# A change to a kernel

A Trainium2 kernel in raw Bass. Each change is traced through the code before it is run; then its result is given, and at the end why.

## The inputs

From the reference program:

~~~python
kernel_name = 'mk_lm_tower_d1_tok_ids768_r4_d7879d'
~~~

The reference program's inputs, by name, type and shape:

~~~text
x: int32 [8, 256]
L0_tok_emb_table: float32 [50257, 64]
L0_tok_spos0: float32 [3, 64]
L0_tok_spos1: float32 [3, 64]
L0_attn_gamma_in: float32 [192]
L0_attn_beta_in: float32 [192]
L0_attn_W_in: float32 [192, 768]
L0_attn_conv_w: float32 [384, 3]
L0_attn_conv_b: float32 [384]
L0_attn_x_proj_w: float32 [2, 384, 44]
L0_attn_dt_w: float32 [2, 12, 384]
L0_attn_dt_b: float32 [2, 384]
L0_attn_A_log: float32 [2, 384, 16]
L0_attn_D_skip: float32 [2, 384]
L0_attn_merge_w: float32 [2]
L0_attn_gamma_out: float32 [384]
L0_attn_beta_out: float32 [384]
L0_attn_W_out: float32 [384, 192]
L0_ffn_router_w: float32 [8, 192]
L0_ffn_probe_w: float32 [24, 192]
L0_ffn_router_emb: float32 [8, 24]
L0_ffn_fatigue: float32 [8]
L0_ffn_energy: float32 [8]
L0_ffn_w_fast1: float32 [8, 192, 768]
L0_ffn_w_slow1: float32 [8, 192, 768]
L0_ffn_h_fast1: float32 [8, 192, 768]
L0_ffn_m_gate1: float32 [8]
L0_ffn_b1: float32 [8, 768]
L0_ffn_w_fast2: float32 [8, 768, 192]
L0_ffn_w_slow2: float32 [8, 768, 192]
L0_ffn_h_fast2: float32 [8, 768, 192]
L0_ffn_m_gate2: float32 [8]
L0_ffn_b2: float32 [8, 192]
~~~

## The kernel

This version passes the check below. Parts that the changes do not touch are left out, as marked.

~~~python
import concourse.bass as bass
from concourse import mybir
from contextlib import ExitStack
FP32 = mybir.dt.float32
BF16 = mybir.dt.bfloat16
I32 = mybir.dt.int32
U32 = mybir.dt.uint32
ALU = mybir.AluOpType
ACT = mybir.ActivationFunctionType
AX = mybir.AxisListType
P = 128
BATCH, SEQ = 8, 256
TOK = BATCH * SEQ
TILES = TOK // P
SUB = 64
NPOS = 3
C = 192
KT, KC = 2, C // 2
DI = 384
DB = DI // P
NS = 16
RANK = 12
GT = 512
NG = TOK // GT
TG = GT // P
SG = GT // SEQ
PAIR = 2
UG = 2 * (NS // PAIR)
NU = NG * UG
IG = UG * DB
ITEMS = NG * IG
E, H = 8, 768
EACH = NU // E
HB = H // P
SEL = 2 * NPOS
STATES, C_BUFS = 4, 3
SP = 3
DR = 24
RC = E + DR + 1 + E
EPS = 1e-5
CH_CONV, CH_CB, CH_DTB, CH_ALOG, CH_D = 0, 3, 4, 6, 38
CH = 40
SHIFT = P.bit_length() - 1
TOP = 2
SLOTS = (TOP * TOK - E) // P + E
AHEAD = 7
HH = H // 2
HP = P // 2
WB = H + HH
WC = WB + HB
GATE_W = DB * GT
SKEW, LINE = 6, 16
DTU_AT = 37856
class Steps:
    def __init__(self, eng, sem, base=0):
        self.eng, self.sem, self.base, self.n = eng, sem, base, 0
    def __call__(self, ins):
        ins.then_inc(self.sem, 1)
        self.n += 1
    def wait(self):
        self.eng.wait_ge(self.sem, self.base + self.n)
    def then(self, ins):
        self(ins)
        self.wait()
def build(nc, tok, emb, spos, pos, chan, w_in, gb_in, xproj, dt_w, gb_out, w_out, merge, w_route, emb_t,
          energy, fatigue, gates12, b1, b2, wf1, ws1, hf1, wf2, ws2, hf2, gates_dram, b_rows, x_rows, y_rows, out):
    ctx = ExitStack()
    with ctx:
        def sb(name, shape, dt=FP32):
            return ctx.enter_context(nc.sbuf_tensor(name, shape, dt))
        def sem(name):
            return ctx.enter_context(nc.semaphore(name))
# ... lines 73 to 91 left out
        zeros = sb("zeros", [P, PAIR, SG])
        ones = sb("ones", [P, P])
        iota_e = sb("iota_e", [P, E])
        iota_i = sb("iota_i", [P, E], I32)
        iota_p = sb("iota_p", [P, P])
        iota_pi = sb("iota_pi", [P, P], I32)
        before = sb("before", [P, P])
# ... lines 99 to 123 left out
        ARENA = 44032
# ... lines 125 to 197 left out
        HOT_B, HOT_A = TOP * TILES * P // 2, TOP * TILES * SLOTS
        PART = TOP * TILES // 4
# ... lines 200 to 202 left out
        w1_at = used[0]
        w1 = cut([E, WC])
        used[0] = w1_at + E * KT * H
        w2_at = used[0]
        w2 = cut([E, HB, C])
        slot_x_t = [cut([2, P]) for _ in range(2)]
        x_cur = [cut([2 * P]) for _ in range(2)]
        w1_cur = [cut([WC]), ln_flat[:, KT * H:KT * H + WC]]
        routed = cut([TILES, RC])
        w_out_sb = cut([DB, C])
        rt = {n: cut([TILES, E]) for n in ("a", "b", "logit", "top", "hot0", "hot1", "gate", "f")}
        rt_i = cut([TILES, E], U32)
        rt_sq = cut([TILES, DR])
        tables = used[0]
        rt_1 = {n: sb("rt1_" + n, [P, TILES]) for n in ("n2", "n", "m", "r", "tp", "d", "e", "s", "g0", "g1")}
        w2_flat = w2.rearrange("p a b c -> p (a b c)")
        w1_all = w1.rearrange("p e a -> p (e a)")
        def y_back(g):
            return w2_flat[:, TG * TOP * C * g:TG * TOP * C * (g + 1)].rearrange("p (t c) -> p t c", t=TG)
        LATE, YT = E // 2, 3
        FREE_W1 = (3, 6, 7)
        gate_back = [dt_all[0][0], dt_all[1][0], dt_all[2][0], dt_all[0][1]]
        used[0] = w2_at + LATE * HB * C
        y_t = [cut([DB, GT]) for _ in range(YT)]
        assert used[0] <= w2_at + E * HB * C
        x_g_t = [ln_flat[0:KC, KT * GT * i:KT * GT * (i + 1)].rearrange("p (k t) -> p k t", k=KT) for i in range(2)]
        h_t = [ln_flat[:, H * i:H * (i + 1)].rearrange("p (a b) -> p a b", b=P) for i in range(2)]
        H_BANKS = (0, 4)
        OUT_BANKS, XT_BANKS, R_BANKS = (3, 5), (0, 3), (2, 7)
        gate_t = ln_flat[0:E, 0:TOK]
        by_et = [ln_flat[:, TOK + E * TILES * i:TOK + E * TILES * (i + 1)] for i in range(8)]
        tot, run_tot, offs, not_first = (m.rearrange("p (e t) -> p e t", e=E) for m in by_et[0:4])
        full, hots, *picked = (m.rearrange("p (t e) -> p t e", e=E) for m in by_et[4:8])
        used[0] = tables
        B2_BANKS, B2_AT = (3, 4, 5, 6, 7, 0, 1, 2), P
        where_f, slot_f, place_f = (cut([TOP, TILES]) for _ in range(3))
        where_i, slot_i, place_i = (cut([TOP, TILES], I32) for _ in range(3))
        past = cut([SLOTS, E], parts=1)
        past_n = cut([SLOTS], parts=1)
        slot_expert = cut([SLOTS], I32, parts=1)
        cnt_i, cnt_s = (cut([E], I32) for _ in range(2))
        n_slots, end_slot, base_row = (cut([E]) for _ in range(3))
        held = cut([SLOTS])
        empty = cut([SLOTS])
        empty_s = cut([SLOTS])
        src_2 = cut([SLOTS], I32)
        src_row = cut([SLOTS], I32)
        dst_row = cut([SLOTS], I32)
        x_g = [cut([TG, C]) for _ in range(NG)]
        sum1 = nc.dram_tensor("summed_first", (E, C, H), FP32, kind="Internal").ap()
        sum2 = nc.dram_tensor("summed_second", (E, P, HB, C), FP32, kind="Internal").ap()
        ps = ctx.enter_context(nc.psum_tensor("ps", [P, 8, 512], FP32))
        Y, X_BANK, T_BANK = 0, 3, 7
        y_ps = ps[:, Y:Y + DB, :].rearrange("p a b -> p (a b)")
        s_tok = sem("tokens_loaded")
        s_front = sem("front_loaded")
        s_par = sem("params_loaded")
# ... lines 260 to 264 left out
        s_sel_t = sem("select_weights_t_ready")
        s_mix_ps = sem("mix_product")
        s_emb = sem("embedding_ready")
        s_ln_in = sem("layer_norm_variance_ready")
        s_rstd_in = sem("layer_norm_rstd_ready")
        s_ident = sem("ident_ready")
        s_setup_v = sem("setup_vector")
        v_step = sem("vector_step")
        a_step = sem("scalar_step")
# ... lines 274 to 314 left out
        s_yv = sem("y_left_banks")
        s_added = sem("layer_output_added")
        s_ln2 = sem("expert_norm_variance_ready")
        s_rstd2 = sem("expert_norm_rstd_ready")
# ... lines 319 to 344 left out
        s_counted = sem("counts_read")
        s_acc = sem("accumulator_started")
        s_slow = sem("slow_weights_staged")
        s_slow_w = sem("slow_weights_scaled")
# ... lines 349 to 386 left out
        WIN_LOADS, PAR_LOADS = 9, 25
        MIX_BANKS, SEL_BANK = (7, 5, 6, 7), 4
        DT_BANK = 2
        BY_ACT = (1, 3, 5)
        FIRST_BANKS = (0, 0, 0, 1, 0, 1, 0, 1)
        c_rows = b_rows
        def unit_of(u):
            g, r = divmod(u, UG)
            return g, r // 2, r % 2
        def alone(eng):
            eng.sem_inc(s_passed, 1)
        block = ctx.enter_context(nc.Block())
        @block.sync
        def _(sp):
            sp.dma_start(tok_sb[:], tok).then_inc(s_tok, 16)
            for i in range(2):
                sp.dma_start(pos_sb[:, 2 * i:2 * (i + 1), :], pos).then_inc(s_front, 16)
            sp.wait_ge(s_setup_v, 1)
            rest = P - KC
            loads = [(chan_sb[:], chan), (w_in_a[0:KC], w_in[:, 0, :]), (w_in_a[KC:P], w_in[0:rest, 1, :]),
# ... lines 407 to 424 left out
            for dst, src in loads[:WIN_LOADS]:
                sp.dma_start(dst, src, allow_slow_non_contiguous=True).then_inc(s_win, 16)
            for g in range(NG):
                sp.wait_ge(s_rows[g], 16 * TG)
            for dst, src in loads[WIN_LOADS:]:
                sp.dma_start(dst, src, allow_slow_non_contiguous=True).then_inc(s_par, 16)
            for g in range(NG):
                if g == 0:
# ... lines 433 to 436 left out
            for j in range(HB):
                sp.dma_start(b1_sb[:, :, j], b1[0, :, P * j:P * (j + 1)].rearrange("e p -> p e"), allow_slow_non_contiguous=True).then_inc(s_b1, 16)
            for g in range(NG):
                sp.wait_ge(s_lb, g + 1)
                for d in range(2):
                    sp.dma_start(c_rows[d, NS * g:NS * (g + 1), :], lb[g % 2][96 + NS * d:96 + NS * (d + 1), :]).then_inc(s_c_st[g % 2], 16)
            def load_c(u):
                g, pair, d = unit_of(u)
                first = NS * g + PAIR * pair
                sp.dma_start(c_bc[u % C_BUFS].rearrange("p n t -> p (n t)"),
                             c_rows[d, first:first + PAIR, :].rearrange("(o n) t -> o (n t)", o=1).to_broadcast([P, PAIR * GT])).then_inc(s_c_ld[u % C_BUFS], 16)
# ... lines 448 to 452 left out
            def stage_slow(e):
                if e:
                    sp.wait_ge(s_summed, 32 * e)
                sp.dma_start(stage1, ws1[e]).then_inc(s_slow, 16)
                sp.dma_start(stage2, ws2[e]).then_inc(s_slow, 16)
            def store_sum(e):
                sp.wait_ge(s_hebb, 32 * (e + 1))
                sp.dma_start(sum1[e].rearrange("(k p) h -> p k h", k=KT), stage1).then_inc(s_summed, 16)
                sp.dma_start(sum2[e], stage2).then_inc(s_summed, 16)
# ... lines 462 to 476 left out
            def load_first(e):
                sp.dma_start(w1[:, e, 0:H], sum1[e, 0:P, :]).then_inc(s_w_ld[e], 16)
                for i in range(2):
                    sp.dma_start(w1[HP * i:HP * (i + 1), e, H:WB], sum1[e, P:C, HH * i:HH * (i + 1)]).then_inc(s_w_ld[e], 16)
            def load_second(e):
                sp.dma_start(w2[:, e], sum2[e]).then_inc(s_w_ld[e], 16)
# ... lines 483 to 507 left out
        def _(pool):
# ... lines 509 to 532 left out
            def times_u(g, d):
                pool.wait_ge(s_dtu_ps, TG * (2 * g + d))
                g_.tensor_tensor(dtu, dt_all[g][d], u_all[g], ALU.mult).then_inc(s_dtu, 1)
            def add_weights(e, first, second, added):
                g_.dma_start(stage1, first[e], accum_op=ALU.add).then_inc(added, 16)
                g_.dma_start(stage2, second[e], accum_op=ALU.add).then_inc(added, 16)
            for i in range(ITEMS):
# ... lines 540 to 543 left out
                if blk == 0:
                    pool.wait_ge(s_c_ld[u % C_BUFS], 16 * (u // C_BUFS + 1))
                e, part = divmod(i - 3 * DB, EACH * DB)
                if part == 1 and 0 <= e < E:
                    pool.wait_ge(s_slow_w, e + 1)
                    add_weights(e, wf1, wf2, s_fast)
                if part == 2 * DB + 1 and 0 <= e < E:
                    pool.wait_ge(s_fast, 32 * (e + 1))
                    add_weights(e, hf1, hf2, s_hebb)
                pool.wait_ge(s_scan, i + 1)
                g_.tensor_tensor(state[i % STATES], state[i % STATES], c_bc[u % C_BUFS], ALU.mult).then_inc(s_mul, 1)
            def gather(s):
                g_.indirect_dma_start(out=slot_rows[:, s, :], out_offset=None, in_=x_rows,
                                      in_offset=bass.IndirectOffsetOnAxis(ap=src_row[:, s:s + 1].bitcast(U32), axis=0)).then_inc(s_gather, 16)
            def gathered(end, n):
                pool.wait_ge(s_gather, 16 * end)
                pool.sem_inc(s_slot_in, n)
            def scatter(s):
                g_.indirect_dma_start(out=y_rows, out_offset=bass.IndirectOffsetOnAxis(ap=dst_row[:, s:s + 1].bitcast(U32), axis=0),
                                      in_=slot_rows[:, s, :], in_offset=None).then_inc(s_scatter, 16)
# ... lines 564 to 581 left out
        def _(dve):
# ... lines 583 to 590 left out
            v.memset(zeros[:], 0.0)
            v.memset(ones[:], 1.0).then_inc(s_setup_v, 1)
            def moments(src, t0, n, m, done):
                for t in range(n):
                    st(v.bn_stats(stats[:, t0 + t, :], src(t)))
                st.wait()
                for t in range(n):
                    last = v.bn_aggr(m[:, t0 + t, :], stats[:, t0 + t, :])
                last.then_inc(done, 1)
            def newton(t0, n, m, root):
                var, r, a, b = m[:, t0:t0 + n, 1], root[:, t0:t0 + n], nt1[:, t0:t0 + n], nt2[:, t0:t0 + n]
                st.then(v.tensor_tensor(a, r, r, ALU.mult))
                st.then(v.scalar_tensor_tensor(b, var, EPS, a, ALU.add, ALU.mult))
                st.then(v.tensor_scalar(a, b, -0.5, 1.5, ALU.mult, ALU.add))
                st.then(v.tensor_tensor(r, r, a, ALU.mult))
            def of_group(g):
                return slice(TG * g, TG * (g + 1))
            def embedded(g, cols, src):
                return v.scalar_tensor_tensor(resid[:, of_group(g), cols], src, float(C) ** 0.5, pos_sb[:, :, cols], ALU.mult, ALU.add)
            def select_logits(g):
                dve.wait_ge(s_rows[g], 16 * TG)
                six = rows[:, of_group(g), 0:SEL].rearrange("p t (i k) -> p t i k", k=NPOS)
                st.then(v.tensor_reduce(sel_m[:, of_group(g)], six, AX.X, ALU.max))
                v.tensor_tensor(sel_d[:, of_group(g)], six, sel_m[:, of_group(g)].unsqueeze(3).to_broadcast([P, TG, 2, NPOS]), ALU.subtract).then_inc(s_sel_d, 1)
            def embed_rows(g):
                if g == 0:
                    dve.wait_ge(s_front, 32)
                st(embedded(g, slice(0, SUB), rows[:, of_group(g), :]))
            def select(g):
                dve.wait_ge(s_sel_e, g + 1)
                st.then(v.tensor_reduce(sel_s[:, of_group(g)], sel_e[:, of_group(g)], AX.X, ALU.add))
                st.then(v.reciprocal(sel_r[:, of_group(g)], sel_s[:, of_group(g)]))
                v.tensor_tensor(sel_w[:, of_group(g)], sel_e[:, of_group(g)], sel_r[:, of_group(g)].unsqueeze(3).to_broadcast([P, TG, 2, NPOS]), ALU.mult).then_inc(s_sel_w, 1)
            def embed_mix(g):
                dve.wait_ge(s_mix_ps, g + 1)
                embedded(g, slice(SUB, C), ps[:, MIX_BANKS[g], :].rearrange("p (t c) -> p t c", t=TG)).then_inc(s_emb, 1)
                dve.wait_ge(s_emb, g + 1)
                st.wait()
                moments(lambda t: resid[:, TG * g + t, :], TG * g, TG, mv, s_ln)
            def norm_first(g):
                group = of_group(g)
                dve.wait_ge(s_rstd, g + 1)
                newton(TG * g, TG, mv, rs)
                st.then(v.tensor_tensor(nt1[:, group], rs[:, group], rs[:, group], ALU.mult))
                v.tensor_tensor(mv2[:, group, 1], mv[:, group, 1], nt1[:, group], ALU.mult).then_inc(s_ln_in, 1)
            def norm_rows(g):
                for t in range(TG * g, TG * (g + 1)):
                    last = v.tensor_scalar(ln_in[:, t, :], resid[:, t, :], mv[:, t, 0:1], rs[:, t:t + 1], ALU.subtract, ALU.mult)
                last.then_inc(s_lnin, 1)
            def norm_second(g):
                dve.wait_ge(s_lnin, g + 1)
                dve.wait_ge(s_rstd_in, g + 1)
                newton(TG * g, TG, mv2, rs2)
                dve.sem_inc(s_rs2, 1)
# ... lines 645 to 659 left out
            def convolve(g):
                for blk in range(DB):
# ... lines 662 to 664 left out
                    cv = conv[g % 2][:, blk, :].rearrange("p (s t) -> p s t", t=SEQ)
                    bank = ps[:, 2 + blk, :]
                    xi = bank.rearrange("p (s t) -> p s t", t=SEQ)
                    st.then(v.tensor_scalar(conv[g % 2][:, blk, :], bank, chan_sb[:, blk, 1:2], chan_sb[:, blk, CH_CB:CH_CB + 1],
                                            ALU.mult, ALU.add))
                    st.then(v.scalar_tensor_tensor(cv[:, :, 1:SEQ], xi[:, :, 0:SEQ - 1], chan_sb[:, blk, 0:1],
# ... lines 671 to 708 left out
            def correction(n):
                w, e = sp_w[n % SP], sp_e[n % SP]
                dve.wait_ge(s_e, n + 1)
                if n in BY_ACT:
                    dve.wait_ge(s_w, BY_ACT.index(n) + 1)
                else:
                    st.then(v.tensor_scalar(w, e, 1.0, None, ALU.add))
                v.scalar_tensor_tensor(w, w, -1.0, e, ALU.add, ALU.subtract).then_inc(s_c, 1)
            def add_pos(n):
                g, d = divmod(n, 2)
                dt = dt_all[g][d]
                dve.wait_ge(s_l, n + 1)
                bank = ps[:, DT_BANK + DB * d:DT_BANK + DB * (d + 1), :].rearrange("p a b -> p (a b)")
                flat = dt.rearrange("p a b -> p (a b)")
                v.scalar_tensor_tensor(flat, bank, 0.0, flat, ALU.max, ALU.add).then_inc(s_pl, 1)
            def subtract_correction(n):
                g, d = divmod(n, 2)
                dt = dt_all[g][d]
                dve.wait_ge(s_pl, n + 1)
                dve.wait_ge(s_c, n + 1)
                v.tensor_tensor(dt, dt, sp_w[n % SP], ALU.subtract).then_inc(s_dt, 1)
            def times_u(d):
                v.tensor_tensor(dtu_b if d else dtu, dt_all[0][d], u_all[0], ALU.mult).then_inc(s_dtu, 1)
# ... lines 732 to 761 left out
            def keep_y(g):
                dve.wait_ge(s_sum, IG * (g + 1))
                v.tensor_copy(y_all[g].rearrange("p t c -> p (t c)"), y_ps).then_inc(s_yv, 1)
            def moments_y(g):
                dve.wait_ge(s_yv, g + 1)
                moments(lambda t: y_all[g][:, t, :], TG * g, TG, mv, s_ln_y)
            def keep_dtu_t(g, d, t):
                n = 8 * g + TG * d + t
                dve.wait_ge(s_dtu_ps, n + 1)
                v.tensor_copy(dtu_t[g % 2][d][:, t, :], ps[:, T_BANK, 0:DI]).then_inc(s_dtu_t, 1)
# ... lines 772 to 782 left out
            def norm_y(g):
                for t in range(TG):
                    i = TG * g + t
                    last = v.tensor_scalar(y_all[g][:, t, :], y_all[g][:, t, :], mv[:, i, 0:1], rs[:, i:i + 1], ALU.subtract, ALU.mult)
                last.then_inc(s_yn, 1)
            def gate_y(g):
                dve.wait_ge(s_gate_ld[g], 16)
                for blk in range(DB):
                    dve.wait_ge(s_yt, DB * g + blk + 1)
                    v.tensor_tensor(y_t[g % YT][:, blk, :], y_t[g % YT][:, blk, :], gate_back[g][:, blk, :], ALU.mult).then_inc(s_yg, 1)
            def add_layer(g):
                dve.wait_ge(s_o_ps, g + 1)
                part = resid[:, TG * g:TG * (g + 1), :]
                v.tensor_tensor(part.rearrange("p (a b) c -> p a (b c)", b=2), part.rearrange("p (a b) c -> p a (b c)", b=2),
                                ps[:, OUT_BANKS[g % 2]:OUT_BANKS[g % 2] + 2, 0:2 * C], ALU.add).then_inc(s_added, 1)
                dve.wait_ge(s_added, g + 1)
                moments(lambda t: resid[:, TG * g + t, :], TG * g, TG, mv2, s_ln2)
            def norm_x(g):
                dve.wait_ge(s_rstd2, g + 1)
                newton(TG * g, TG, mv2, rs2)
                for t in range(TG):
                    i = TG * g + t
                    last = v.tensor_scalar(x_g[g][:, t, :], resid[:, i, :], mv2[:, i, 0:1], rs2[:, i:i + 1], ALU.subtract, ALU.mult)
                last.then_inc(s_xg, 1)
# ... lines 807 to 844 left out
            def by_tile(m):
                return m[:].unsqueeze(2).to_broadcast([P, TILES, E])
            def by_expert(m):
                return m[:].unsqueeze(1).to_broadcast([P, TILES, E])
# ... lines 849 to 883 left out
            st.then(v.tensor_copy(n_slots, cnt_s))
            st.then(v.tensor_tensor_scan(end_slot, ones[:, 0:E], n_slots, 0.0, ALU.mult, ALU.add))
            st(v.tensor_tensor(past, iota_p[0:1, 0:SLOTS].unsqueeze(2).to_broadcast([1, SLOTS, E]),
                               end_slot[0:1, :].unsqueeze(1).to_broadcast([1, SLOTS, E]), ALU.is_ge))
# ... lines 888 to 897 left out
            for k in range(TOP):
                st(v.tensor_reduce(where_f[:, k, :], picked[k], AX.X, ALU.add))
            st.then(v.tensor_reduce(past_n, past, AX.X, ALU.add))
            st(v.tensor_scalar(slot_expert, past_n, float(E - 1), None, ALU.min))
            st.then(v.tensor_copy(where_i, where_f))
            st(v.tensor_scalar(slot_i, where_i, SHIFT, None, ALU.logical_shift_right))
            st.then(v.tensor_scalar(place_i, where_i, P - 1, None, ALU.bitwise_and))
            st(v.tensor_copy(slot_f, slot_i))
            st.then(v.tensor_copy(place_f, place_i))
            def each(m, n):
                return m.rearrange("p k t -> p (k t)").unsqueeze(2).to_broadcast([P, TOP * TILES, n])
            v.tensor_tensor(is_slot, iota_p[:, 0:SLOTS].unsqueeze(1).to_broadcast([P, TOP * TILES, SLOTS]), each(slot_f, SLOTS), ALU.is_equal).then_inc(s_is_slot, 1)
            dve.wait_ge(s_is_slot, 1)
            v.tensor_tensor(hot_a[:, :, 0, :], is_slot, each(row_hi[:], SLOTS), ALU.mult).then_inc(s_hot_a, 1)
            for part in range(4):
                turn = slice(PART * part, PART * (part + 1))
                v.tensor_tensor(hot_b[:, turn, :], iota_p[:].unsqueeze(1).to_broadcast([P, PART, P]), each(place_f, P)[:, turn, :],
                                ALU.is_equal).then_inc(s_place, 1)
            dve.wait_ge(s_held, 1)
            st.then(v.tensor_copy(empty_s, ps[:, 2, 0:SLOTS]))
            st.then(v.tensor_tensor(held, ps[:, 2, SLOTS:2 * SLOTS], empty_s, ALU.add))
            st(v.tensor_scalar(src_2, held, -1.0, 0.0, ALU.add, ALU.max))
            st.then(v.tensor_scalar(empty, held, 0.0, None, ALU.is_equal))
            v.tensor_scalar(src_row, src_2, 1, None, ALU.logical_shift_right).then_inc(s_src, 1)
            st.then(v.tensor_tensor(empty_s, empty, spare[:], ALU.mult))
            v.scalar_tensor_tensor(dst_row, held, -1.0, empty_s, ALU.add, ALU.add).then_inc(s_dst, 1)
            for first, bank, n in ((5, 0, 3), (0, 3, 5)):
                part = resid[:, 2 * first:2 * (first + n), :].rearrange("p (a b) c -> p a (b c)", b=2)
                last = v.tensor_tensor(part, part, ps[:, bank:bank + n, B2_AT:B2_AT + 2 * C], ALU.add)
            last.then_inc(s_acc, 1)
            def relu(s, half):
                dve.wait_ge(s_h_ps, s + 1)
                if not isinstance(s, int) or s >= 2:
                    dve.wait_ge(s_o2, s)
                bias = w1_cur[half][:, WB:WC]
                for i in range(2):
                    hid = h_t[half][:, 3 * i:3 * (i + 1), :]
                    added = v.tensor_tensor(hid, ps[:, H_BANKS[half] + i, 0:HH].rearrange("p (a b) -> p a b", b=P),
                                            bias[:, 3 * i:3 * (i + 1)].unsqueeze(2).to_broadcast([P, 3, P]), ALU.add)
                    if i == 0:
                        added.then_inc(s_hb, 1)
                        dve.wait_ge(s_hb, s + 1)
                    else:
                        added.then_inc(s_hr, 1)
                        dve.wait_ge(s_hr, s + 1)
                    v.scalar_tensor_tensor(hid, hid, 0.0, hid, ALU.max, ALU.mult).then_inc(s_h[i], 1)
            def keep(s):
                dve.wait_ge(s_o2, s + 2)
                row = slot_rows[:, bass.ds(s, 1), :].rearrange("p a c -> p (a c)") if not isinstance(s, int) else slot_rows[:, s, :]
                v.tensor_copy(row, ps[:, 3, 0:C]).then_inc(s_y, 1)
            dve.sem_inc(s_y, 1)
            relu(0, 0)
            with dve.Fori(0, (SLOTS - 1) // 2) as pair:
                for i in range(2):
                    relu(2 * pair + 1 + i, 1 - i)
                    keep(2 * pair + i)
            keep(SLOTS - 1)
            for g in range(NG):
                dve.wait_ge(s_back[g], 16)
                if g == 0:
                    dve.wait_ge(s_acc, 1)
                if g:
                    tiles = slice(TG * g, TG * (g + 1))
                    for t in range(TG):
                        i = g * TG + t
                        st(v.scalar_tensor_tensor(resid[:, i, :], y_back(g)[:, t, 0:C], rt_1["g0"][:, i:i + 1], resid[:, i, :], ALU.mult, ALU.add))
                    dve.wait_ge(s_scaled, g)
                    st.wait()
                    v.tensor_tensor(resid[:, tiles, :], resid[:, tiles, :], y_back(g)[:, :, C:2 * C], ALU.add).then_inc(s_final, 1)
                    continue
                for k in range(TOP):
                    for t in range(TG):
                        i = g * TG + t
                        last = v.scalar_tensor_tensor(resid[:, i, :], y_back(g)[:, t, C * k:C * k + C], rt_1[f"g{k}"][:, i:i + 1],
                                                      resid[:, i, :], ALU.mult, ALU.add)
                        if k == 0:
                            st(last)
                    if k == 0:
                        st.wait()
                last.then_inc(s_final, 1)
        @block.scalar
        def _(act):
            a = nc.scalar
            a.preload_act_table_set("natural_log_exp_and_others")
            st = Steps(act, a_step)
            def rstd(t0, n, m, root, ready, k, done):
                act.wait_ge(ready, k)
                st.then(a.activation(nt2[:, t0:t0 + n], m[:, t0:t0 + n, 1], ACT.Ln, bias=eps_sb[:]))
                a.activation(root[:, t0:t0 + n], nt2[:, t0:t0 + n], ACT.Exp, scale=-0.5).then_inc(done, 1)
            act.wait_ge(s_mix_z, 1)
            for t in range(TG):
                for i in range(2):
                    row = SEL * t + NPOS * i
                    act.dma_start(mix_w[row:row + NPOS, t, SUB * i:SUB * (i + 1)],
                                  spos[:, NPOS * SUB * i:NPOS * SUB * (i + 1)].rearrange("o (k c) -> (o k) c", k=NPOS)).then_inc(s_mix_w, 16)
            act.wait_ge(s_setup_v, 1)
            def select_exp(g):
                group = slice(TG * g, TG * (g + 1))
                act.wait_ge(s_sel_d, g + 1)
                a.activation(sel_e[:, group], sel_d[:, group], ACT.Exp).then_inc(s_sel_e, 1)
            def keep_sel_t(g):
                act.wait_ge(s_sel_ps, g + 1)
                if g >= 2:
                    act.wait_ge(s_mix_ps, g - 1)
                a.activation(sel_t[g % 2], ps[0:TG * SEL, SEL_BANK, P * g:P * (g + 1)], ACT.Copy).then_inc(s_sel_t, 1)
            def first_root(g):
                rstd(TG * g, TG, mv, rs, s_ln, g + 1, s_rstd)
            def second_root(g):
                rstd(TG * g, TG, mv2, rs2, s_ln_in, g + 1, s_rstd_in)
            def norm_in(g):
                act.wait_ge(s_rs2, g + 1)
                if g >= 2:
                    act.wait_ge(s_xn_ps, g - 1)
                for t in range(TG):
                    i = g * TG + t
                    st(a.activation(xn[g % 2][:, t, 0:C], ln_in[:, i, :], ACT.Copy, scale=rs2[:, i:i + 1]))
                st.wait()
                a.activation(xn[g % 2][:, :, C:2 * P], xn[g % 2][:, :, P:C], ACT.Copy).then_inc(s_xn, 1)
            def keep_xn_t(g):
                act.wait_ge(s_xn_ps, g + 1)
                if g >= 2:
                    act.wait_ge(s_z, DB * (g - 1))
                    act.wait_ge(s_xi, DB * (g - 1))
                for k in range(2):
                    a.activation(xn_t[g % 2][:, k, :], ps[:, k, :], ACT.Identity, scale=gb_in_sb[:, k, 0:1],
                                 bias=gb_in_sb[:, k, 1:2]).then_inc(s_xn_t, 1)
            def keep_z(g, blk, func):
                act.wait_ge(s_z, DB * g + blk + 1)
                a.activation(sz[g][:, blk, :], ps[:, 5 + blk, :], func).then_inc(s_sz, 1)
            def keep_u(g, blk):
                act.wait_ge(s_conv, DB * g + blk + 1)
                a.activation(u_all[g][:, blk, :], conv[g % 2][:, blk, :], ACT.Silu).then_inc(s_u, 1)
            def keep_lb(g):
                act.wait_ge(s_lb_ps, g + 1)
                if g >= 2:
                    act.wait_ge(s_c_st[g % 2], 32)
                a.activation(lb[g % 2], ps[:, 0, :], ACT.Identity, scale=row_scale[:], bias=row_one[:]).then_inc(s_lb, 1)
# ... lines 1035 to 1089 left out
            def keep_first_dtu_t(i):
                act.wait_ge(s_dtu_ps, i + 1)
                a.activation(dtu_t[0][i // TG][:, i % TG, :], ps[:, FIRST_BANKS[i], 0:DI], ACT.Copy).then_inc(s_dtu_t, 1)
            def keep_bt(g):
                act.wait_ge(s_bt_ps, g + 1)
                a.activation(bt[:, TG * g:TG * (g + 1), :], ps[:, 1, 0:TG * 2 * NS].rearrange("p (t n) -> p t n", t=TG), ACT.Copy).then_inc(s_bt, 1)
# ... lines 1096 to 1126 left out
            def scale_x(u):
                g, pair, d = unit_of(u)
                act.wait_ge(s_dtu_t, 8 * g + TG * (d + 1))
                if u >= 2:
                    act.wait_ge(s_x_ps, DB * (u - 1))
                for t in range(TG):
                    col = NS * d + PAIR * pair
                    a.activation(x_t[u % 2][:, t, :], dtu_t[g % 2][d][:, t, :], ACT.Copy, scale=bt[:, TG * g + t, col:col + 1])
                for t in range(TG):
                    col = NS * d + PAIR * pair + 1
                    last = a.activation(b_diag[u % 2][:, t, :], ident[:], ACT.Copy, scale=bt[:, TG * g + t, col:col + 1])
                last.then_inc(s_x_t, 1)
            def exps(u):
                g, pair, d = unit_of(u)
                lo, hi = (1, SEQ) if d == 0 else (0, SEQ - 1)
                for blk in range(DB):
                    if u >= 2:
                        act.wait_ge(s_scan, DB * (u - 2) + blk + 1)
                    out_a = decay[d][blk].rearrange("p n (s t) -> p n s t", t=SEQ)
                    src = dt_all[g][d][:, blk, :].rearrange("p (s t) -> p s t", t=SEQ)
                    for n in range(PAIR):
                        last = a.activation(out_a[:, n, :, lo:hi], src[:, :, lo:hi], ACT.Exp,
                                            scale=neg_a[:, blk, d, PAIR * pair + n:PAIR * pair + n + 1])
                    last.then_inc(s_decay, 1)
            def scale_slow(e):
                act.wait_ge(s_slow, 32 * (e + 1))
                for staged, parts, row in ((stage1, KC, 0), (stage2, P, 1)):
                    last = a.activation(staged, staged, ACT.Copy, scale=mg_sb[0:parts, row, e:e + 1])
                last.then_inc(s_slow_w, 1)
            def edges(d):
                for blk in range(DB):
                    edge = decay[d][blk].rearrange("p n (s t) -> p n s t", t=SEQ)[:, :, :, 0 if d == 0 else SEQ - 1]
                    last = a.activation(edge, zeros[:], ACT.Copy)
                last.then_inc(s_edge, 1)
# ... lines 1161 to 1189 left out
            def keep_y_t(g):
                act.wait_ge(s_yt_ps, g + 1)
                if g >= YT:
                    act.wait_ge(s_o_ps, g - YT + 1)
                for blk in range(DB):
                    a.activation(y_t[g % YT][:, blk, :], ps[:, blk, :], ACT.Identity, scale=gb_out_sb[:, 0, blk:blk + 1],
                                 bias=gb_out_sb[:, 1, blk:blk + 1]).then_inc(s_yt, 1)
            def store_x(g):
                act.wait_ge(s_xg, g + 1)
                act.dma_start(x_rows[GT * g:GT * (g + 1), :].rearrange("(t p) c -> p t c", p=P), x_g[g]).then_inc(s_xs, 16)
            def keep_x_g_t(g):
                act.wait_ge(s_xg_ps, g + 1)
                if g >= 2:
                    act.wait_ge(s_r_ps, g - 1)
                bank = XT_BANKS[g % 2]
                a.activation(x_g_t[g % 2], ps[0:KC, bank:bank + KT, :], ACT.Copy).then_inc(s_xg_t, 1)
            def keep_routed(g):
                act.wait_ge(s_r_ps, g + 1)
                a.activation(routed[:, TG * g:TG * (g + 1), :],
                             ps[:, R_BANKS[g % 2], :].rearrange("p (t c) -> p t c", t=TG)[:, :, 0:RC], ACT.Copy).then_inc(s_r, 1)
            def rstd_x(g):
                rstd(TG * g, TG, mv2, rs2, s_ln2, g + 1, s_rstd2)
# ... lines 1212 to 1244 left out
            a.activation(rt_1["e"][:], rt_1["d"][:], ACT.Exp).then_inc(s_ge, 1)
            for part in range(4):
                act.wait_ge(s_gt_ps, part + 1)
                a.activation(gate_t[:, GT * part:GT * (part + 1)], ps[0:E, 3 + part, :], ACT.Copy).then_inc(s_gt, 1)
            act.wait_ge(s_is_slot, 1)
            for k in range(TOP):
                rows_k = slice(TILES * k, TILES * (k + 1))
                a.activation(hot_a[:, rows_k, 1, :], is_slot[:, rows_k, :], ACT.Copy, scale=row_lo[:, k:k + 1]).then_inc(s_hot_a, 1)
            def copy_x(s, half):
                act.wait_ge(s_slot_in, s + 1)
                if not isinstance(s, int) or s >= 2:
                    act.wait_ge(s_xt_ps, s - 1)
                row = slot_rows[:, bass.ds(s, 1), :].rearrange("p a c -> p (a c)")
                a.activation(x_cur[half][:, 0:C], row, ACT.Copy)
                a.activation(x_cur[half][:, C:2 * P], row[:, P:C], ACT.Copy).then_inc(s_xc, 1)
            def keep_x_t(s, half):
                act.wait_ge(s_xt_ps, s + 1)
                if not isinstance(s, int) or s >= 2:
                    act.wait_ge(s_h_ps, s - 1)
                a.activation(slot_x_t[half], ps[:, 2, 0:2 * P].rearrange("p (k t) -> p k t", t=P), ACT.Copy).then_inc(s_xt, 1)
            def copy_w(s, half):
                e = a.value_load(slot_expert[0:1, bass.ds(s, 1)], min_val=0, max_val=E - 1)
                act.wait_ge(s_w1, e + 1)
                if not isinstance(s, int) or s >= 2:
                    act.wait_ge(s_hr, s - 1)
                a.activation(w1_cur[half], w1_all[:, bass.ds(e * WC, WC)], ACT.Copy).then_inc(s_wc, 1)
            act.wait_ge(s_dst, 1)
            act.wait_ge(s_bias, 1)
            copy_w(0, 0)
            copy_x(0, 0)
            keep_x_t(0, 0)
            copy_x(1, 1)
            copy_w(1, 1)
            copy_x(2, 0)
            keep_x_t(1, 1)
            with act.Fori(0, (SLOTS - 3) // 2) as pair:
                for i in range(2):
                    s = 2 * pair + 1 + i
                    copy_w(s + 1, i)
                    copy_x(s + 2, 1 - i)
                    keep_x_t(s + 1, i)
            copy_w(SLOTS - 1, 0)
            keep_x_t(SLOTS - 1, 0)
            for g in range(1, NG):
                act.wait_ge(s_back[g], 16)
                for t in range(TG):
                    y = y_back(g)[:, t, C:2 * C]
                    last = a.activation(y, y, ACT.Copy, scale=rt_1["g1"][:, TG * g + t:TG * g + t + 1])
                last.then_inc(s_scaled, 1)
        @block.tensor
        def _(pe):
            t_ = nc.tensor
            mm = t_.matmul
            def transpose(o, src, parts, start=True, at=0):
                return mm(o, src, ident[at:at + parts, at:at + parts], start=start, stop=True, is_transpose=True, skip_group_check=True)
            pe.wait_ge(s_ident, 1)
            def select_transpose(g):
                pe.wait_ge(s_sel_w, g + 1)
                transpose(ps[0:TG * SEL, SEL_BANK, P * g:P * (g + 1)], sel_w[:, TG * g:TG * (g + 1)].rearrange("p t i k -> p (t i k)"), P).then_inc(s_sel_ps, 1)
            def mix_product(g):
                if g == 0:
                    pe.wait_ge(s_mix_w, 16 * 2 * TG)
                pe.wait_ge(s_sel_t, g + 1)
                if g == 3:
                    pe.wait_ge(s_emb, 1)
                mm(ps[:, MIX_BANKS[g], :], sel_t[g % 2], mix_w.rearrange("p t c -> p (t c)"), start=True, stop=True).then_inc(s_mix_ps, 1)
            def norm_transposes(g):
                pe.wait_ge(s_xn, g + 1)
                for t in range(TG):
                    for k in range(2):
                        last = transpose(ps[:, k, P * t:P * t + P], xn[g % 2][:, t, P * k:P * k + P], P)
                last.then_inc(s_xn_ps, 1)
            def in_products(g, blocks):
                x = xn_t[g % 2]
                for b in blocks:
                    if g:
                        pe.wait_ge(s_conv if b < DB else s_sz, DB * (g - 1) + b % DB + 1)
                    mm(ps[:, 2 + b, :], w_in_a[:, P * b:P * b + P], x[:, 0, :], start=True, stop=False)
                for i, b in enumerate(blocks):
                    part = slice(HP * i, HP * (i + 1))
                    mm(ps[:, 2 + b, :], w_in_b[part, P * b:P * b + P], x[part, 1, :], start=False, stop=True).then_inc(s_xi if b < DB else s_z, 1)
            for g in range(2):
                select_transpose(g)
                mix_product(g)
            norm_transposes(0)
            select_transpose(2)
            mix_product(2)
            pe.wait_ge(s_win, 16 * WIN_LOADS)
            pe.wait_ge(s_xn_t, 2)
            in_products(0, (0, 1))
            select_transpose(3)
            mix_product(3)
            in_products(0, (2,))
            norm_transposes(1)
            pe.wait_ge(s_emb, 3)
            in_products(0, (3, 4))
            pe.wait_ge(s_emb, 4)
            in_products(0, (5,))
            pe.wait_ge(s_xn_t, 4)
            in_products(1, (3, 4))
            in_products(1, (5,))
            norm_transposes(2)
            in_products(1, (0, 1))
            in_products(1, (2,))
            pe.wait_ge(s_xn_t, 6)
            norm_transposes(3)
            for g in range(2, NG):
                pe.wait_ge(s_xn_t, 2 * (g + 1))
                for blk in range(DB):
                    in_products(g, (blk, DB + blk))
            def projections(g):
                pe.wait_ge(s_u, DB * (g + 1))
                if g == 0:
                    pe.wait_ge(s_xn_t, 2 * NG)
                if g:
                    pe.wait_ge(s_lb, g)
                for blk in range(DB):
                    last = mm(ps[:, 0, :], w_x[:, blk, :], u_all[g][:, blk, :], start=blk == 0, stop=blk == DB - 1)
                last.then_inc(s_lb_ps, 1)
            pe.wait_ge(s_par, 16 * PAR_LOADS)
# ... lines 1365 to 1367 left out
            pe.wait_ge(s_esq, 1)
            mm(ps[:, 1, 0:E], ones[0:DR, :], emb_sq[:], start=True, stop=True)
            for k in range(KT):
                last = mm(ps[0:KC, 1, (1 + k) * E:(2 + k) * E], w_probe[:, KC * k:KC * k + KC], emb_t_sb[:], start=True, stop=True)
            last.then_inc(s_rset, 1)
            def dtu_transposes(src, t, at):
                for blk in range(DB):
                    c = at + P * blk
                    last = transpose(ps[:, c // GT, c % GT:c % GT + P], src[:, blk, P * t:P * t + P], P)
                last.then_inc(s_dtu_ps, 1)
            def first_dtu_transposes(i):
                d, t = divmod(i, TG)
                pe.wait_ge(s_dtu, d + 1)
                before_i = [j for j in range(i) if FIRST_BANKS[j] == FIRST_BANKS[i]]
                if before_i:
                    pe.wait_ge(s_dtu_t, before_i[-1] + 1)
                elif FIRST_BANKS[i] == 0:
                    pe.wait_ge(s_lb, NG)
                else:
                    pe.wait_ge(s_bt, NG)
                dtu_transposes(dtu_b if d else dtu, t, FIRST_BANKS[i] * GT)
            for g in range(NG):
                pe.wait_ge(s_lb, g + 1)
                for d in range(2):
                    for blk in range(DB):
                        if g:
                            pe.wait_ge(s_pl, 2 * (g - 1) + d + 1)
                        mm(ps[:, DT_BANK + DB * d + blk, :], dt_w_sb[:, d, P * blk:P * blk + P],
                           lb[g % 2], start=True, stop=True).then_inc(s_dt_ps, 1)
                    if d == 0 and g + 1 < NG:
                        projections(g + 1)
# ... lines 1399 to 1407 left out
            def x_blocks_of(i):
# ... lines 1409 to 1414 left out
                if i >= 2:
                    pe.wait_ge(s_scan, i - 1)
                bank = X_BANK + PAIR * (i % 2)
                for t in range(TG):
                    transpose(ps[:, bank, P * t:P * t + P], x_t[u % 2][:, t, cols], P)
                for t in range(TG):
                    last = mm(ps[:, bank + 1, P * t:P * t + P], dtu_t[g % 2][d][:, t, cols], b_diag[u % 2][:, t, :], start=True, stop=True)
                last.then_inc(s_x_ps, 1)
            def add(i):
                g, k = divmod(i, IG)
                blk = i % DB
                pe.wait_ge(s_mul, i + 1)
                if g and k == 0:
                    pe.wait_ge(s_yv, g)
                for n in range(PAIR):
                    for t in range(TG):
                        c = t * DB + blk
                        first = k == 0 and n == 0 and (t == 0 or c // 4 != (c - DB) // 4)
                        last = transpose(y_ps[:, P * c:P * c + P], state[i % STATES][:, n, P * t:P * t + P], P, start=first)
                last.then_inc(s_sum, 1)
            def skip_term(g, t):
                for blk in range(DB):
                    c = t * DB + blk
                    mm(y_ps[:, P * c:P * c + P], u_all[g][:, blk, P * t:P * t + P], skip[:, blk, :], start=False, stop=True,
                       skip_group_check=True)
            for i in range(2, TG + 2):
                first_dtu_transposes(i)
            pe.wait_ge(s_skip, 1)
            LAG = 3
# ... lines 1444 to 1465 left out
            def y_transposes(g):
                pe.wait_ge(s_yn, g + 1)
                if g:
                    pe.wait_ge(s_yt, DB * g)
                for t in range(TG):
                    for blk in range(DB):
                        last = transpose(ps[:, blk, P * t:P * t + P], y_all[g][:, t, P * blk:P * blk + P], P)
                last.then_inc(s_yt_ps, 1)
            def out_product(g):
                pe.wait_ge(s_w_out, 16)
                pe.wait_ge(s_yg, DB * (g + 1))
                if g >= 2:
                    pe.wait_ge(s_added, g - 1)
                for t in range(TG):
                    for blk in range(DB):
                        last = mm(ps[:, OUT_BANKS[g % 2] + t // 2, C * (t % 2):C * (t % 2) + C], y_t[g % YT][:, blk, P * t:P * t + P], w_out_sb[:, blk, :],
                                  start=blk == 0, stop=blk == DB - 1)
                last.then_inc(s_o_ps, 1)
            def x_g_transposes(g):
                pe.wait_ge(s_wr, 1)
                pe.wait_ge(s_xg, g + 1)
                if g == 0:
                    pe.wait_ge(s_yt, DB * NG)
                if g == 1:
                    pe.wait_ge(s_added, NG - 1)
                if g >= 2:
                    pe.wait_ge(s_xg_t, g - 1)
                for t in range(TG):
                    for k in range(KT):
                        last = transpose(ps[0:KC, XT_BANKS[g % 2] + k, P * t:P * t + P], x_g[g][:, t, KC * k:KC * k + KC], P)
                last.then_inc(s_xg_ps, 1)
            def route(g):
                pe.wait_ge(s_xg_t, g + 1)
                if g >= 2:
                    pe.wait_ge(s_r, g - 1)
                for t in range(TG):
                    for k in range(KT):
                        last = mm(ps[:, R_BANKS[g % 2], P * t:P * t + RC], x_g_t[g % 2][:, k, P * t:P * t + P], w_route_sb[:, k, :],
                                  start=k == 0, stop=k == KT - 1)
                last.then_inc(s_r_ps, 1)
            y_transposes(0)
            y_transposes(1)
            out_product(0)
            y_transposes(2)
            out_product(1)
            y_transposes(3)
            out_product(2)
            out_product(3)
            x_g_transposes(0)
            x_g_transposes(1)
            route(0)
            x_g_transposes(2)
            route(1)
            x_g_transposes(3)
            route(2)
            route(3)
            pe.wait_ge(s_hots, 1)
            hot_cols = hots.rearrange("p t e -> p (t e)")
            mm(ps[:, 0, 0:TILES * E], before[:], hot_cols, start=True, stop=True)
            mm(ps[:, 1, 0:TILES * E], ones[:], hot_cols, start=True, stop=True).then_inc(s_cnt, 1)
            pe.wait_ge(s_gate, 1)
            for part in range(4):
                for t in range(TG):
                    last = transpose(ps[0:E, 3 + part, P * t:P * t + P], rt["gate"][:, TG * part + t, :], P)
                last.then_inc(s_gt_ps, 1)
            pe.wait_ge(s_gt, 4)
            pe.wait_ge(s_counted, 1)
            for i in range(TILES):
                bank = B2_BANKS[i // 2]
                mm(ps[:, bank, B2_AT + C * (i % 2):B2_AT + C * (i % 2 + 1)], gate_t[:, P * i:P * i + P], b2_sb[:], start=True, stop=True,
                   skip_group_check=True)
            pe.wait_ge(s_hot_a, 1 + TOP)
            for i in range(TOP * TILES):
                if i % PART == 0:
                    pe.wait_ge(s_place, i // PART + 1)
                last = mm(ps[:, 2, 0:2 * SLOTS], hot_b[:, i, :], hot_a[:, i, :, :].rearrange("p h b -> p (h b)"), start=i == 0, stop=i == TOP * TILES - 1)
            last.then_inc(s_held, 1)
            pe.wait_ge(s_acc, 1)
            w2_all = w2.rearrange("p e a b -> p (e a b)")
            def expert_of(s):
                return t_.value_load(slot_expert[0:1, bass.ds(s, 1)], min_val=0, max_val=E - 1)
            def x_transposes(s, half):
                pe.wait_ge(s_xc, s + 1)
                for k in range(2):
                    last = transpose(ps[:, 2, P * k:P * k + P], x_cur[half][:, P * k:P * k + P], P)
                last.then_inc(s_xt_ps, 1)
            def first_product(s, half):
                pe.wait_ge(s_wc, s + 1)
                pe.wait_ge(s_xt, s + 1)
                if not isinstance(s, int) or s >= 2:
                    pe.wait_ge(s_hr, s - 1)
                for j in range(HB):
                    mm(ps[:, H_BANKS[half] + j // 3, P * (j % 3):P * (j % 3) + P], w1_cur[half][:, P * j:P * j + P], slot_x_t[half][:, 0, :],
                       start=j % 3 == 0, stop=False, skip_group_check=True)
                for j in range(HB // 2):
                    for i in range(2):
                        rows = slice(HP * i, HP * (i + 1))
                        last = mm(ps[:, H_BANKS[half] + i, P * j:P * j + P], w1_cur[half][rows, H + P * j:H + P * (j + 1)], slot_x_t[half][rows, 1, :],
                                  start=False, stop=True, skip_group_check=True)
                last.then_inc(s_h_ps, 1)
            def second_product(s, half, e):
                pe.wait_ge(s_w2, e + 1)
                pe.wait_ge(s_h[0], s + 1)
                pe.wait_ge(s_y, s + 1)
                for j in range(HB):
                    if j == HB // 2:
                        pe.wait_ge(s_h[1], s + 1)
                    last = mm(ps[:, 3, 0:C], h_t[half][:, j, :], w2_all[:, bass.ds(e * (HB * C) + j * C, C)], start=j == 0, stop=j == HB - 1)
                last.then_inc(s_o2, 1)
            pe.wait_ge(s_dst, 1)
# ... lines 1576 to 1580 left out
            def slot(s, half):
                first_product(s, half)
                if not (isinstance(s, int) and s == SLOTS - 1):
                    x_transposes(s + 1, 1 - half)
                second_product(s - 1, 1 - half, expert_of(s - 1))
# ... lines 1586 to 1591 left out
def _positions():
    import numpy as np
    depth = C // 2
    depths = (np.arange(depth, dtype=np.float32) / np.float32(depth))[None, :]
    rates = (np.float32(1.0) / np.power(np.float32(10000.0), depths)).astype(np.float32)
    rad = np.arange(SEQ, dtype=np.float32)[:, None] * rates
    table = np.concatenate([np.sin(rad), np.cos(rad)], axis=-1).astype(np.float32)
    return np.ascontiguousarray(table.reshape(SEQ // P, P, C).transpose(1, 0, 2))
def kernel(**inputs):
# ... lines 1601 to 1604 left out
    def per_channel(m, blocks):
        return m.reshape((blocks, m.shape[0] // blocks) + m.shape[1:]).swapaxes(0, 1)
    def per_expert(m, blocks):
        return m.reshape(E, blocks, m.shape[1] // blocks, m.shape[2]).transpose(0, 2, 1, 3)
# ... lines 1609 to 1639 left out
    aps = {k: nc.dram_tensor(k, m.shape, mybir.dt.from_np(m.dtype), kind="ExternalInput").ap() for k, m in arrays.items()}
    out = nc.dram_tensor("out", (TOK, C), FP32, kind="ExternalOutput").ap()
    gates_dram = nc.dram_tensor("gates_dram", (NG, P, GATE_W), FP32, kind="Internal").ap()
    b_rows = nc.dram_tensor("b_rows", (2, NG * NS, GT), FP32, kind="Internal").ap()
    x_rows = nc.dram_tensor("x_rows", (TOK, C), FP32, kind="Internal").ap()
    y_rows = nc.dram_tensor("y_rows", (TOP * TOK + SLOTS * P, C), FP32, kind="Internal").ap()
# ... lines 1646 to 1649 left out
~~~

## The check

Each version is built for the chip and then run in the instruction-level simulator with its race detector on. The run must end, and the outputs must be finite and agree with the reference within bounds. A version can fail by a data race, a semaphore race, a deadlock, NaN or inf, wrong values, a read of memory that it has not written, or a refusal by the build. The simulator fills memory that was never written with NaN and refuses most reads of bytes that still belong to an earlier tile.

## Change 1, to the kernel above

~~~diff
--- before.py
+++ after.py
@@ -228,7 +228,7 @@
         x_g_t = [ln_flat[0:KC, KT * GT * i:KT * GT * (i + 1)].rearrange("p (k t) -> p k t", k=KT) for i in range(2)]
         h_t = [ln_flat[:, H * i:H * (i + 1)].rearrange("p (a b) -> p a b", b=P) for i in range(2)]
         H_BANKS = (0, 4)
-        OUT_BANKS, XT_BANKS, R_BANKS = (3, 5), (0, 3), (2, 7)
+        OUT_BANKS, XT_BANKS, R_BANKS, FREE_BANK = (3, 5), (0, 3), (2, 7), 6
         gate_t = ln_flat[0:E, 0:TOK]
         by_et = [ln_flat[:, TOK + E * TILES * i:TOK + E * TILES * (i + 1)] for i in range(8)]
         tot, run_tot, offs, not_first = (m.rearrange("p (e t) -> p e t", e=E) for m in by_et[0:4])
@@ -923,8 +923,7 @@
             v.scalar_tensor_tensor(dst_row, held, -1.0, empty_s, ALU.add, ALU.add).then_inc(s_dst, 1)
             for first, bank, n in ((5, 0, 3), (0, 3, 5)):
                 part = resid[:, 2 * first:2 * (first + n), :].rearrange("p (a b) c -> p a (b c)", b=2)
-                last = v.tensor_tensor(part, part, ps[:, bank:bank + n, B2_AT:B2_AT + 2 * C], ALU.add)
-            last.then_inc(s_acc, 1)
+                v.tensor_tensor(part, part, ps[:, bank:bank + n, B2_AT:B2_AT + 2 * C], ALU.add).then_inc(s_acc, 1)
             def relu(s, half):
                 dve.wait_ge(s_h_ps, s + 1)
                 if not isinstance(s, int) or s >= 2:
@@ -955,7 +954,7 @@
             for g in range(NG):
                 dve.wait_ge(s_back[g], 16)
                 if g == 0:
-                    dve.wait_ge(s_acc, 1)
+                    dve.wait_ge(s_acc, 2)
                 if g:
                     tiles = slice(TG * g, TG * (g + 1))
                     for t in range(TG):
@@ -1298,6 +1297,10 @@
             def transpose(o, src, parts, start=True, at=0):
                 return mm(o, src, ident[at:at + parts, at:at + parts], start=start, stop=True, is_transpose=True, skip_group_check=True)
             pe.wait_ge(s_ident, 1)
+            pe.wait_ge(s_setup_v, 1)
+            def stay_awake(n, bank):
+                for _ in range(n):
+                    mm(ps[:, bank, 0:P], ones[:], ones[:], start=True, stop=True, skip_group_check=True)
             def select_transpose(g):
                 pe.wait_ge(s_sel_w, g + 1)
                 transpose(ps[0:TG * SEL, SEL_BANK, P * g:P * (g + 1)], sel_w[:, TG * g:TG * (g + 1)].rearrange("p t i k -> p (t i k)"), P).then_inc(s_sel_ps, 1)
@@ -1323,9 +1326,13 @@
                 for i, b in enumerate(blocks):
                     part = slice(HP * i, HP * (i + 1))
                     mm(ps[:, 2 + b, :], w_in_b[part, P * b:P * b + P], x[part, 1, :], start=False, stop=True).then_inc(s_xi if b < DB else s_z, 1)
-            for g in range(2):
-                select_transpose(g)
-                mix_product(g)
+            stay_awake(30, 0)
+            select_transpose(0)
+            mix_product(0)
+            stay_awake(18, 0)
+            select_transpose(1)
+            mix_product(1)
+            stay_awake(6, 0)
             norm_transposes(0)
             select_transpose(2)
             mix_product(2)
@@ -1512,13 +1519,18 @@
             out_product(2)
             out_product(3)
             x_g_transposes(0)
+            stay_awake(3, R_BANKS[0])
             x_g_transposes(1)
+            stay_awake(1, R_BANKS[0])
             route(0)
+            pe.wait_ge(s_added, NG)
+            stay_awake(4, FREE_BANK)
             x_g_transposes(2)
             route(1)
             x_g_transposes(3)
             route(2)
             route(3)
+            stay_awake(24, FREE_BANK)
             pe.wait_ge(s_hots, 1)
             hot_cols = hots.rearrange("p t e -> p (t e)")
             mm(ps[:, 0, 0:TILES * E], before[:], hot_cols, start=True, stop=True)
@@ -1534,6 +1546,7 @@
                 bank = B2_BANKS[i // 2]
                 mm(ps[:, bank, B2_AT + C * (i % 2):B2_AT + C * (i % 2 + 1)], gate_t[:, P * i:P * i + P], b2_sb[:], start=True, stop=True,
                    skip_group_check=True)
+            stay_awake(8, 1)
             pe.wait_ge(s_hot_a, 1 + TOP)
             for i in range(TOP * TILES):
                 if i % PART == 0:
@@ -1541,6 +1554,8 @@
                 last = mm(ps[:, 2, 0:2 * SLOTS], hot_b[:, i, :], hot_a[:, i, :, :].rearrange("p h b -> p (h b)"), start=i == 0, stop=i == TOP * TILES - 1)
             last.then_inc(s_held, 1)
             pe.wait_ge(s_acc, 1)
+            stay_awake(10, 1)
+            pe.wait_ge(s_acc, 2)
             w2_all = w2.rearrange("p e a b -> p (e a b)")
             def expert_of(s):
                 return t_.value_load(slot_expert[0:1, bass.ds(s, 1)], min_val=0, max_val=E - 1)
~~~

### Trace

1. The hunks in order.
- `FREE_BANK = 6` is added.
- DVE: each of the two b2 adds now increments `s_acc` (banks 0-2, then banks 3-7), so the total is 2.
- DVE: the final loop waits `s_acc >= 2`.
- PE: a new `wait_ge(s_setup_v, 1)`; `stay_awake(n, bank)` writes `ps[:, bank, 0:128]` from `ones`, with `start=True`.
- PE front: 30, 18 and 6 dummies into bank 0.
- PE routing: 3 and 1 dummies into bank 2, `wait_ge(s_added, 4)`, then 4 and 24 dummies into bank 6.
- PE: 8 dummies into bank 1 after the b2 matmuls.
- PE: `s_acc >= 1`, 10 dummies into bank 1, `s_acc >= 2`.

2. Operands. `ones` is a [128, 128] fp32 SBUF tensor. The output is 128 fp32 columns inside one bank, and TensorE may write PSUM. Is `ones` written before the first read? `v.memset(ones[:], 1.0).then_inc(s_setup_v, 1)` carries the increment, and the new PE wait for 1 stands before `stay_awake(30, 0)`. The product is 128.0, a finite value. The memset is in the DVE setup and has no printed wait on PE, so this wait is met.

3. Front dummies, bank 0. The front's select and mix banks are `SEL_BANK = 4` and `MIX_BANKS = (7, 5, 6, 7)`. The first printed reader of bank 0 is `keep_xn_t(0)`, behind `act.wait_ge(s_xn_ps, 1)`, and that increment rides the last transpose of `norm_transposes(0)`. All 54 dummies are issued before that transpose. The Trainium skill (PSUM — Partial Sum Buffer) states that matmuls start and complete in program order, so the dummies have landed before the increment. `norm_transposes(0)` writes columns 128t for t = 0..3 with `start=True`, and t = 0 overwrites 0:128. No dummy value survives to the ACT read.

4. Dummies into bank 2 after `x_g_transposes(0)`. Can they meet a reader? Bank 2 last held block 2 of `y_transposes(3)`, read by `keep_y_t(3)` for blk = 2, whose activation brings `s_yt` to 12. `x_g_transposes(0)` has `pe.wait_ge(s_yt, DB * NG)` = 12, which orders that read before the 3 dummies. The x transposes use banks 0,1 (even g) and 3,4 (odd g), so `keep_x_g_t` does not touch bank 2. The next reader is `keep_routed(0)`, behind `s_r_ps >= 1` from `route(0)`, which is issued after all 4 dummies. RC = 8+24+1+8 = 41; `route(0)` overwrites 0:41 at k = 0 with `start=True`, and `keep_routed` reads only `[:, :, 0:RC]`. The leftover 128.0 in columns 41:128 stays unread.

5. Dummies into bank 6. `OUT_BANKS[1] = 5`, so `out_product(1)` and `out_product(3)` write banks 5,6, and `add_layer(1)` and `add_layer(3)` read them. `add_layer(3)` brings `s_added` to 4, and the new `pe.wait_ge(s_added, NG)` stands before the first dummy. Can that wait hang? `add_layer(3)` needs `s_o_ps >= 4` from `out_product(3)`, already issued. The DVE call order (lines 807 to 844) is left out. The printed DVE functions of this phase wait, among others, on `s_o_ps`, `s_yt`, `s_rstd2` and `s_gate_ld`. `s_rstd2` comes from ACT, whose call order (1212 to 1244) is also left out. A cycle would need ACT to block on `s_xg_ps >= 3` or `s_r_ps >= 2` ahead of a root that DVE needs before `add_layer(3)`. Yet `x_g_transposes(2)` itself needs `norm_x(2)`, hence `rstd_x(2)`, and `add_layer(3)` needs no root of group 3. The printed dependencies therefore form no cycle. The 24 later dummies see readers only on bank 2 (`route(2)`) and bank 7 (`route(3)`). Bank 6 is next written by the gate transpose for part = 3, `ps[0:8, 6, 128t:...]`, `start=True`, and ACT reads `ps[0:E, 6, :]` after `s_gt_ps >= 4`; t = 0 replaces the dummy data on partitions 0..7.

6. `stay_awake(8, 1)` after the b2 matmuls. `B2_BANKS[6] = 1` holds tiles 12 and 13 at columns 128:320 and 320:512. The dummies write 0:128, which is disjoint. Does `start=True` harm them? The same page states that `first_mm` clears the written-bits of the bank and leaves the data. Each b2 matmul is a single `start=True, stop=True` group, and nothing accumulates onto it afterwards, so tiles 12 and 13 stay intact. The earlier reader of bank 1 is the count read of `mm(ps[:, 1, 0:TILES * E], ...)`, columns 0:128. `pe.wait_ge(s_counted, 1)` precedes the b2 loop, and the semaphore is named "counts_read"; its increment lies in left-out lines. The later reader is the DVE add of banks 0..2, which follows `dve.wait_ge(s_held, 1)`. `s_held` rides the last of the 32 matmuls into bank 2, issued after the dummies. The open group `start=i == 0` sits in bank 2 and begins after the dummies, so its bits are untouched.

7. `s_acc` by hand. Trip one, (5, 0, 3): `resid[:, 10:16]` adds `ps[:, 0:3, 128:512]`, and `s_acc` becomes 1. Trip two, (0, 3, 5): `resid[:, 0:10]` adds banks 3..7, and `s_acc` becomes 2. The mapping agrees with `B2_BANKS`: tiles 10,11 are in bank 0 and tiles 0,1 in bank 3. Can the wait for 1 be met by trip two? Both increments sit on DVE instructions, and that page calls the VectorE queue strict FIFO. The kernel counts back-to-back DVE increments in the same way on `s_place`, and the value 1 comes from the one issuing queue only. After the wait for 1, the read of banks 0..2 is complete, so the 10 dummies enter bank 1 while trip two reads only banks 3..7; the banks differ.

8. After `pe.wait_ge(s_acc, 2)` PE stands where the old wait put it, with both adds done, before the slot loop writes banks 0,1,2,3,4,5. In `first_product` for half 0, j = 3 writes bank 1, columns 0:128, with `start=j % 3 == 0` true. It clears the bits and overwrites the dummy sum; j = 4, 5 overwrite on clear bits, and the second loop accumulates. The DVE wait for 2 covers both adds before `resid` is read at g = 0. The value 2 is reached, since both adds depend only on `s_held`, which PE raises before waiting. Lines 483 to 507 and 564 to 581 are left out, so any other user of `s_acc` is unseen.

9. Weighing. No printed line gives a fault: every dummy group follows a wait covering the bank's last reader and precedes, in PE order, the matmul that releases the next reader. The riskiest new access is `stay_awake(10, 1)` beside the DVE b2 adds, closed by `pe.wait_ge(s_acc, 1)` with the first trip covering banks 0..2. Next is bank 6, closed by `pe.wait_ge(s_added, NG)`. The residual risks are a hang through the left-out call orders and the count read of bank 1. The forecast is a pass.

Verdict before the run: it passes the check (chance of passing: 88 in 100).

### Result

The version passed the check.

## Why change 1 passed

A near version failed with a data race:

~~~text
PsumBankConflict: PSUM bank conflict (core 0): DVE READ(ps) and the earlier PE WRITE(ps) both use PSUM bank 1, partitions 0-31, and nothing orders them: the earlier instruction is PE instruction #3694 and engine DVE is only synchronized with PE instructions through #3679.
Prior Instruction I-9197 :  PE Matmult out=[dt.float32@ps_set+512:[[4096, 128], [1, 128]]] in=[dt.float32@ones_set:[[128, 128], [1, 128]], dt.float32@ones_set:[[128, 128], [1, 128]]] start_tensor_calc=True stop_tensor_calc=True tile_size=(128, 128) tile_position=(0, 0) 
[cut]
~~~

From that version to this one:

~~~diff
--- before.py
+++ after.py
@@ -924,6 +924,5 @@
             for first, bank, n in ((5, 0, 3), (0, 3, 5)):
                 part = resid[:, 2 * first:2 * (first + n), :].rearrange("p (a b) c -> p a (b c)", b=2)
-                last = v.tensor_tensor(part, part, ps[:, bank:bank + n, B2_AT:B2_AT + 2 * C], ALU.add)
-            last.then_inc(s_acc, 1)
+                v.tensor_tensor(part, part, ps[:, bank:bank + n, B2_AT:B2_AT + 2 * C], ALU.add).then_inc(s_acc, 1)
             def relu(s, half):
                 dve.wait_ge(s_h_ps, s + 1)
@@ -956,5 +955,5 @@
                 dve.wait_ge(s_back[g], 16)
                 if g == 0:
-                    dve.wait_ge(s_acc, 1)
+                    dve.wait_ge(s_acc, 2)
                 if g:
                     tiles = slice(TG * g, TG * (g + 1))
@@ -1555,6 +1554,7 @@
                 last = mm(ps[:, 2, 0:2 * SLOTS], hot_b[:, i, :], hot_a[:, i, :, :].rearrange("p h b -> p (h b)"), start=i == 0, stop=i == TOP * TILES - 1)
             last.then_inc(s_held, 1)
-            stay_awake(16, 1)
             pe.wait_ge(s_acc, 1)
+            stay_awake(10, 1)
+            pe.wait_ge(s_acc, 2)
             w2_all = w2.rearrange("p e a b -> p (e a b)")
             def expert_of(s):
~~~

The place most open to a fault is the group of dummy matmuls into bank 1 beside the DVE adds of `ps[:, bank:bank + n, B2_AT:B2_AT + 2 * C]`. The first add, `(5, 0, 3)`, reads banks 0 to 2 behind only `dve.wait_ge(s_held, 1)`. This version gives each add its own `then_inc(s_acc, 1)` and puts `stay_awake(10, 1)` after `pe.wait_ge(s_acc, 1)`, so bank 1 has been read and only banks 3 to 7 remain in use. `pe.wait_ge(s_acc, 2)` then guards the slot loop.

The near version had `stay_awake(16, 1)` between `last.then_inc(s_held, 1)` and `pe.wait_ge(s_acc, 1)`. The message names a `ones` matmul, PE #3694, in bank 1, while DVE is synchronized only through #3679, likely the `s_held` matmul; 15 later falls among the 16 dummies. The DVE read is likely the first add.

The rule comes from the message and from the Trainium skill (PSUM — Partial Sum Buffer), which agree: two engines in one bank and quadrant must be ordered, even on disjoint columns, here 0:128 against 128:512. The skill states that when two such accesses coincide the chip raises an error and the reads mostly return wrong data. Neither version was run on a chip.

The trace in hindsight. Step 7 decided it: with `s_acc` at 1 the add over banks 0 to 2 is complete, and the 10 dummies meet only the read of banks 3 to 7. The near version's conflict is that same pair without the wait.

Three steps rested on left-out lines. Step 5 could not see the DVE and ACT call orders around `pe.wait_ge(s_added, NG)`. Step 6 took the meaning of `s_counted` from its name "counts_read". Step 8 left other users of `s_acc` unseen. The simulator pass settles all three for the check: no hang, no bank conflict, no semaphore race.

To carry over. When dummy matmuls are added to keep TensorE busy, check each group's bank on both sides: a wait covering the bank's last reader must precede it, and no other engine's read of that bank that this wait does not cover may already be released by an earlier increment. Disjoint columns in the same bank and quadrant do not remove the conflict.
